# A change to a kernel

A Trainium2 kernel in raw Bass. Each change is traced through the code before it is run; then its result is given, and at the end why.

## The inputs

From the reference program:

~~~python
kernel_name = 'mk_audio_tower_d2_tok_audfeat512_r4_128af0'
~~~

The reference program's inputs, by name, type and shape:

~~~text
x: float32 [64, 125, 128]
L0_tok_Wl: float32 [124, 128]
L0_tok_bl: float32 [124]
L0_tok_bias: float32 [128]
L0_tok_Wc: float32 [512, 128, 31]
L0_tok_bc: float32 [512]
L0_tok_W2: float32 [128, 512]
L0_tok_b2: float32 [128]
L0_attn_wq: complex64 [8, 16, 16]
L0_attn_wk: complex64 [8, 16, 16]
L0_attn_wv: complex64 [8, 16, 16]
L0_attn_w1: complex64 [128, 128]
L0_attn_w2: complex64 [128, 128]
L0_attn_gn_scale: float32 [128]
L0_attn_gn_bias: float32 [128]
L0_ffn_Wg: float32 [128, 8]
L0_ffn_W1: float32 [8, 128, 512]
L0_ffn_b1: float32 [8, 512]
L0_ffn_W2: float32 [8, 512, 128]
L0_ffn_b2: float32 [8, 128]
L1_attn_Wq: float32 [128, 512]
L1_attn_Wkv: float32 [128, 1024]
L1_attn_Wo: float32 [512, 128]
L1_attn_mu: float32 [2, 8, 64]
L1_attn_gamma: float32 [128]
L1_attn_beta: float32 [128]
L1_ffn_gate_w: float32 [128, 16]
L1_ffn_gate_b: float32 [16]
L1_ffn_shared_w1: float32 [128, 192]
L1_ffn_shared_b1: float32 [192]
L1_ffn_shared_w2: float32 [96, 128]
L1_ffn_shared_b2: float32 [128]
L1_ffn_shared_act: float32 [5]
L1_ffn_expert_w1: float32 [16, 128, 192]
L1_ffn_expert_b1: float32 [16, 192]
L1_ffn_expert_w2: float32 [16, 96, 128]
L1_ffn_expert_b2: float32 [16, 128]
L1_ffn_expert_act: float32 [16, 5]
~~~

## The kernel

This version passes the check below. Parts that the changes do not touch are left out, as marked.

~~~python
import math
from contextlib import ExitStack
import numpy as np
import concourse.bass as bass
from concourse import mybir
F32 = mybir.dt.float32
F32R = mybir.dt.float32r
U32 = mybir.dt.uint32
ALU = mybir.AluOpType
ACT = mybir.ActivationFunctionType
AX = mybir.AxisListType
NB, T, C = 64, 125, 128
# ... lines 13 to 16 left out
S = T - KT + 1
SP = S + 1
GB = 4
NG = NB // GB
N = GB * SP
# ... lines 22 to 27 left out
E1, FI = 16, 96
# ... lines 29 to 46 left out
    for first, end in zip(starts, ends):
# ... lines 48 to 51 left out
        def sb(name, shape, dt=F32):
            return ctx.enter_context(nc.sbuf_tensor("a_" + name, shape, dt))
        def pb(name):
            return ctx.enter_context(nc.psum_tensor("a_" + name, [128, 512], F32))
        def sem(name):
            signals.append(sems.enter_context(nc.semaphore("a_" + name)))
            return signals[-1]
# ... lines 59 to 68 left out
        EARLY, HELD = (6, 4, 4), 4
# ... lines 70 to 87 left out
        at = [0]
# ... lines 89 to 101 left out
        at[0] = 0
# ... lines 103 to 115 left out
        s_raw = [sem(f"raw_in{s}") for s in range(WS)]
# ... lines 117 to 126 left out
        s_cmm, s_zc, s_ez, s_rz, s_z, s_omm, s_h = (
            sem("z_time"), sem("z_copied"), sem("z_exp"), sem("z_relu"), sem("z"), sem("out_product"),
            sem("h"))
# ... lines 130 to 561 left out
    def __init__(self, nc, ctx, sems, signals, name, ident, eps, p_t, p_x, rows=SP, tiles=GB):
        def sb(n, shape):
            return ctx.enter_context(nc.sbuf_tensor(f"{name}_{n}", shape, F32))
        def sem(n):
            signals.append(sems.enter_context(nc.semaphore(f"{name}_{n}")))
            return signals[-1]
        self.nc, self.ident, self.eps, self.p_t, self.p_x, self.rows, self.tiles = nc, ident, eps, p_t, p_x, rows, tiles
# ... lines 569 to 576 left out
        self.s_hg, self.s_t1, self.s_stats, self.s_mv = sem("hg"), sem("to_rows"), sem("stats"), sem("mean_var")
        self.s_held = sem("dve_waits")
        self.s_var, self.s_rstd, self.s_xn, self.s_t2, self.s_xT = (
            sem("var_eps"), sem("rstd"), sem("xn"), sem("to_columns"), sem("xT"))
    def copy_in(self, dve, g, src, view=lambda ap: ap):
        dve.wait_ge(self.s_t1, g)
        self.nc.vector.tensor_copy(view(self.hg[:, :]), src).then_inc(self.s_hg, 1)
    def to_rows(self, pe, g):
        pe.wait_ge(self.s_hg, g + 1)
        pe.wait_ge(self.s_xn, g)
        for n in range(self.tiles):
            last = self.nc.tensor.transpose(self.p_t[0:self.rows, n * 128:(n + 1) * 128],
                                            self.hg[:, n * self.rows:(n + 1) * self.rows], self.ident[:, :])
        last.then_inc(self.s_t1, 1)
    def statistics(self, dve, g, rows=None):
# ... lines 592 to 604 left out
    def inverse_root(self, pool, g):
        pool.wait_ge(self.s_var, g + 1)
        self.nc.gpsimd.tensor_tensor(self.rstd[:, :], self.var[:, :], self.power[:, :], ALU.pow).then_inc(self.s_rstd, 1)
# ... lines 608 to 615 left out
    def to_columns(self, pe, g):
        pe.wait_ge(self.s_xn, g + 1)
        for n in range(self.tiles):
            last = self.nc.tensor.transpose(self.p_x[:, n * self.rows:(n + 1) * self.rows], self.xn[:, n, :],
                                            self.ident[0:self.rows, 0:self.rows])
        last.then_inc(self.s_t2, 1)
# ... lines 622 to 624 left out
def phase_retention_and_first_mixture(nc, own_sems, sems, used, w, hT, ident, slots):
    own, signals = [], []
    with ExitStack() as ctx:
        def sb(name, shape, dt=F32):
            return ctx.enter_context(nc.sbuf_tensor("b_" + name, shape, dt))
        def pb(name):
            return ctx.enter_context(nc.psum_tensor("b_" + name, [128, 512], F32))
        def sem(name):
            own.append(own_sems.enter_context(nc.semaphore("b_" + name)))
            return own[-1]
        def fb(name, shape, dt=F32):
            return ctx.enter_context(nc.sbuf_tensor("c_" + name, shape, dt))
        def fsem(name):
            signals.append(sems.enter_context(nc.semaphore("c_" + name)))
            return signals[-1]
        ROWS, FG = 128, NB * SP // WIDE
# ... lines 641 to 671 left out
        p_t, p_y = pb("p_t"), pb("p_y")
        p_p = [pb("p_p0"), pb("p_p1")]
# ... lines 674 to 682 left out
        s_t3, s_u, s_prod, s_om, s_h = sem("yn_columns"), sem("u"), sem("gated"), sem("out_product"), sem("h")
# ... lines 684 to 686 left out
        FQ = E0 * NF
# ... lines 688 to 693 left out
        b1 = fb("b1", [128, FQ])
# ... lines 695 to 706 left out
        shares = [fb(f"shares{i}", [128, 2, WIDE]) for i in range(2)]
        gelu_in = [pool_a[:, 1024 * i:1024 * (i + 1)].rearrange("p (a n) -> p a n", a=2) for i in range(SLOTS)]
        hid = [pool_b[:, 1024 * i:1024 * (i + 1)].rearrange("p (a n) -> p a n", a=2) for i in range(SLOTS)]
        both = [pool_c[:, WIDE * i:WIDE * (i + 1)] for i in range(SLOTS)]
# ... lines 711 to 717 left out
        s_kept, s_spread = fsem("shares_in_dram"), fsem("shares_spread")
        s_up, s_sc, s_ge, s_bo, s_down = fsem("up"), fsem("scaled"), fsem("gelu"), fsem("both"), fsem("down")
        s_mixed, s_set, s_b2, s_b2b = fsem("h"), fsem("set"), fsem("b2_sum"), fsem("b2_both")
# ... lines 721 to 762 left out
        CONST, FCONST = 16 * 7, 16 * 3
# ... lines 764 to 841 left out
            def route(g):
                pe.wait_ge(fln.s_xT, g + 1)
                for n in range(GB):
                    last = nc.tensor.matmul(p_t[0:ROWS, n * E0:(n + 1) * E0], fln.xT[:, n * ROWS:(n + 1) * ROWS], wg[:, :],
                                            start=True, stop=True, skip_group_check=True)
                last.then_inc(s_route, 1)
# ... lines 848 to 947 left out
        def _(act):
# ... lines 949 to 970 left out
            def copy_x(g, s):
                if exists(g - 2):
                    act.wait_ge(s_gate, g - 1)
                ln.copy_out(act, g, xT[s])
            def copy_in(g):
                act.wait_ge(ln.s_t1, g)
                nc.scalar.copy(ln.hg[:, :], h_flat[:, bass.ds(g * N, N)]).then_inc(ln.s_hg, 1)
            def normalise(g):
                act.wait_ge(s_nmr, g + 1)
                act.wait_ge(ln.s_t2, g)
                for n in range(GB):
                    last = nc.scalar.activation(ln.xn[:, n, :], p_t[0:SP, n * 128:(n + 1) * 128], ACT.Identity,
                                                bias=nmr[:, n:n + 1], scale=ln.rstd[:, n:n + 1])
# ... lines 984 to 1041 left out
            def mix(g, s, before, after):
                for q in range(FQ):
                    act.wait_ge(s_sc, FQ * g + q + 1 + SLOTS)
                    act.wait_ge(s_bo, FQ * g + q + 1)
                    nc.scalar.activation(hid[q % SLOTS][:, :, :], gelu_in[q % SLOTS][:, :, :], ACT.Gelu,
                                         bias=b1[:, q:q + 1]).then_inc(s_ge, 1)
# ... lines 1048 to 1056 left out
        def _(pool):
# ... lines 1058 to 1073 left out
            def exp_gap(g):
                pool.wait_ge(s_gap, g + 1)
                nc.gpsimd.tensor_tensor(odds[:, :], euler[:, :], gap[:, :], ALU.pow).then_inc(s_odds, 1)
# ... lines 1077 to 1119 left out
        def _(dve):
# ... lines 1121 to 1123 left out
            def negative_mean(g):
                dve.wait_ge(ln.s_rstd, g + 1)
                if exists(g - 1):
                    dve.wait_ge(ln.s_xn, g)
                v.scalar_tensor_tensor(nmr[:, :], ln.mv[:, :, 0], -1.0, ln.rstd[:, :], ALU.mult, ALU.mult)\
                    .then_inc(s_nmr, 1)
# ... lines 1130 to 1149 left out
            def masks(g, n):
# ... lines 1151 to 1250 left out
            def scale(g, q, s):
# ... lines 1252 to 1256 left out
            def store_h(g, s):
                dve.wait_ge(s_down, FQ * (g + 1) + SLOTS)
                at = h_flat[:, bass.ds(g * WIDE, WIDE)]
                v.scalar_tensor_tensor(at, p_o[s][:, 0:WIDE], b2_both[:, :], at, ALU.add, ALU.add).then_inc(s_mixed, 1)
# ... lines 1261 to 1298 left out
class Routing:
    N, ROWS, NG, PG, HALVES, RX = WIDE, 128, NB * SP // WIDE, WIDE // NB, 128 // NB, 4
    FAR = 3.0e38
    def __init__(self, nc, ctx, sems, signals, hT, ident, slots, s_sent):
        def sb(name, shape, dt=F32):
            return ctx.enter_context(nc.sbuf_tensor("r_" + name, shape, dt))
        def sem(name):
            signals.append(sems.enter_context(nc.semaphore("r_" + name)))
            return signals[-1]
        N, ROWS, NG, RX = self.N, self.ROWS, self.NG, self.RX
# ... lines 1309 to 1311 left out
        self.before = sb("before", [128, 128])
# ... lines 1313 to 1342 left out
        self.par = sb("par", [FI, 5, E1 + 1])
        self.b1 = sb("b1", [FI, 2, E1 + 1])
# ... lines 1345 to 1354 stand in the diff
            sem("to_columns"), sem("xT"), sem("gate_logits"), sem("logit"), sem("top"), sem("gap"), sem("want"), sem("less"))
        self.s_hots, self.s_hot, self.s_upto, self.s_ranks, self.s_carry, self.s_rank, self.s_mine = (
# ... lines 1357 to 1363 stand in the diff
            sp.dma_start(dst, src).then_inc(self.s_const, 16)
        for dst, src in ((self.par[:, :, :], w["epar"]), (self.b1[:, :, :], w["eb1"]), (self.sw1[:, :], w["eS1"]),
# ... lines 1366 to 1381 stand in the diff
        return self.hT[:, :, p * self.PG:(p + 1) * self.PG].rearrange("p b (k n) -> p n k b", n=GB)
    def as_tokens(self, ap):
        return ap.rearrange("p (n k b) -> p n k b", n=GB, b=NB)
    def free(self, eng, p):
        if p >= self.RX:
            eng.wait_ge(self.s_sent[p % self.RX], 16 * 2 * GB * (p // self.RX))
    def copy_in(self, act, p):
        if p >= 2:
            act.wait_ge(self.s_t1, p - 1)
        self.nc.scalar.copy(self.as_tokens(self.hg[p % 2][:, :]), self.tokens(p)).then_inc(self.s_hg, 1)
    def rows(self, pe, p, bank):
        pe.wait_ge(self.s_hg, p + 1)
        for n in range(GB):
            last = self.nc.tensor.transpose(bank[0:self.ROWS, n * 128:(n + 1) * 128],
                                            self.hg[p % 2][:, n * self.ROWS:(n + 1) * self.ROWS], self.ident[:, :])
        last.then_inc(self.s_t1, 1)
    def keep_rows(self, act, p, bank):
        act.wait_ge(self.s_t1, p + 1)
        self.nc.scalar.copy(self.acc[:, p, :, :], bank[:, :].rearrange("p (n c) -> p n c", n=GB)).then_inc(self.s_kept, 1)
    def statistics(self, dve, p):
# ... lines 1402 to 1414 left out
    def inverse_root(self, pool, p):
        pool.wait_ge(self.s_var, p + 1)
        self.nc.gpsimd.tensor_tensor(self.rstd[:, :], self.var[:, :], self.power[:, :], ALU.pow).then_inc(self.s_rstd, 1)
    def normalise(self, eng, e, p):
# ... lines 1419 to 1425 left out
    def repeat_rows(self, eng, copy, p):
        x = self.rows_x[p % self.RX]
        eng.wait_ge(self.s_xn, p + 1)
        copy(x[:, 1, :, 0:128], x[:, 0, :, 0:128]).then_inc(self.s_dup, 1)
    def number_rows(self, eng, e, p):
        self.free(eng, p)
        e.tensor_copy(self.rows_x[p % self.RX][:, :, :, 129].bitcast(U32), self.ids[:, :, p * GB:(p + 1) * GB])\
            .then_inc(self.s_ids, 1)
    def columns(self, pe, p, bank):
        pe.wait_ge(self.s_xn, p + 1)
        for n in range(GB):
            last = self.nc.tensor.transpose(bank[:, n * self.ROWS:(n + 1) * self.ROWS], self.rows_x[p % self.RX][:, 0, n, 0:128],
                                            self.ident[0:self.ROWS, 0:self.ROWS])
        last.then_inc(self.s_t2, 1)
    def copy_x(self, act, p, bank):
        act.wait_ge(self.s_t2, p + 1)
        self.nc.scalar.copy(self.xT[p][:, :], bank[:, :]).then_inc(self.s_xT, 1)
    def route(self, pe, p, bank):
        pe.wait_ge(self.s_xT, p + 1)
        for n in range(GB):
            last = self.nc.tensor.matmul(bank[0:self.ROWS, n * E1:(n + 1) * E1], self.xT[p][:, n * self.ROWS:(n + 1) * self.ROWS],
                                         self.wg[:, :], start=True, stop=True, skip_group_check=True)
        last.then_inc(self.s_route, 1)
    def read_logits(self, dve, p, bank):
# ... lines 1450 to 1455 left out
    def choose(self, dve, p):
# ... lines 1457 to 1474 left out
    def masks(self, dve, p):
# ... lines 1476 to 1485 left out
    def hots_before(self, eng, e, p):
        eng.wait_ge(self.s_hots, p + 1)
        for n in range(1, GB):
            eng.wait_ge(self.s_upto, 4 * p + n)
            e.tensor_tensor(self.upto[:, n + 1, :], self.upto[:, n, :], self.hots[:, n, :], ALU.add)\
                .then_inc(self.s_upto, 1)
    def exp_gap(self, pool, p):
        pool.wait_ge(self.s_gap, p + 1)
        if p >= 1:
            pool.wait_ge(self.s_share, p)
        self.nc.gpsimd.tensor_tensor(self.odds[:, :], self.euler[:, :], self.gap[:, :], ALU.pow).then_inc(self.s_odds, 1)
    def prefix(self, pe, p, bank):
        pe.wait_ge(self.s_upto, 4 * p + 4)
        self.nc.tensor.matmul(bank[:, 0:E1], self.before[:, :], self.upto[:, GB, :], start=True, stop=True, skip_group_check=True)
        self.nc.tensor.matmul(bank[:, E1:2 * E1], self.ones[:, :], self.upto[:, GB, :], start=True, stop=True,
                              skip_group_check=True).then_inc(self.s_ranks, 1)
    def read_prefix(self, dve, p, bank):
# ... lines 1503 to 1510 left out
    def ranks(self, eng, e, p):
# ... lines 1512 to 1522 left out
    def places(self, dve, p):
# ... lines 1524 to 1530 left out
    def shares(self, dve, p):
# ... lines 1532 to 1539 left out
    def send(self, pool, p, which=range(2 * GB)):
# ... lines 1541 to 1545 left out
        for at in which:
# ... lines 1547 to 1550 left out
def phase_attention(nc, block, sems, used, w, hT, ident, r):
    signals = []
    with ExitStack() as ctx:
        def sb(name, shape, dt=F32):
            return ctx.enter_context(nc.sbuf_tensor("d_" + name, shape, dt))
        def pb(name, shape=(128, 512)):
            return ctx.enter_context(nc.psum_tensor("d_" + name, list(shape), F32))
        def sem(name):
            signals.append(sems.enter_context(nc.semaphore("d_" + name)))
            return signals[-1]
        PB = 4
        NSTEP = SP // PB
        M = PB * NB
        NT = PB // 2
        SCALE = AD ** -0.5
# ... lines 1566 to 1592 left out
        p_p = [pb("p_p0"), pb("p_p1")]
        p_t, p_w, p_pt, p_v = pb("p_t"), pb("p_w"), pb("p_pt"), pb("p_v")
        ln1 = Layernorm(nc, ctx, sems, signals, "d_ln1", ident, LN_EPS, p_t, p_t, rows=128, tiles=NT)
        ln2 = Layernorm(nc, ctx, sems, signals, "d_ln2", ident, LN_EPS, p_w, p_w, rows=128, tiles=NT)
        s_const, s_set, s_proj, s_q, s_k, s_v = (
            sem("const"), sem("set"), sem("projected"), sem("q"), sem("k"), sem("v"))
        s_qsq, s_ksq = sem("q_squares"), sem("k_squares")
        s_s, s_r0, s_dist, s_min, s_low, s_shift, s_exp, s_sum, s_inv, s_prob = (
            sem("scores"), sem("r0"), sem("dist"), sem("min"), sem("low"), sem("shifted"), sem("exp"),
            sem("sum"), sem("inv"), sem("prob"))
        s_held = sem("pe_waits")
        s_nmr = [sem("mean_rstd1"), sem("mean_rstd2")]
        s_pt, s_ptc, s_pv, s_vec, s_wo, s_res, s_y2, s_h = (
            sem("probT_made"), sem("probT"), sem("values"), sem("vec"), sem("out_product"), sem("x_kept"), sem("y2"),
            sem("h"))
        def columns(g):
            return hT[:, :, g * PB:(g + 1) * PB].rearrange("p n s -> p s n")
# ... lines 1610 to 1616 stand in the diff
            return slice(64 * a, 64 * a + 64)
        def exists(g):
            return 0 <= g < NSTEP
# ... lines 1620 to 1626 left out
        CONST = 16 * 8
        @block.tensor
        def _(pe):
# ... lines 1630 to 1669 left out
            def turn(g, t):
# ... lines 1671 to 1678 left out
            def apply(g, s, t):
# ... lines 1680 to 1704 left out
            def output(g):
# ... lines 1706 to 1715 left out
            def body(g, s):
# ... lines 1717 to 1754 left out
                if here:
                    if g >= 4:
                        pe.wait_ge(r.s_kept if g % 2 == 0 else r.s_xT, g // 2 - 1)
                    apply(g, s, 0)
                if last:
                    ln2.to_rows(pe, g - 1)
            ln1.to_rows(pe, 0)
            ln1.to_columns(pe, 0)
            pe.wait_ge(s_const, CONST)
            pe.wait_ge(r.s_const, r.CONST)
            pe.wait_ge(r.s_set, r.SET)
            for i in range(2 * NHP):
                project(0, i)
# ... lines 1768 to 1773 stand in the diff
                if hp == 0 and exists(g - 2):
                    act.wait_ge(s_s, NT * (g - 1))
                act.wait_ge(s_proj, 10 * g + 2 * hp + 1)
                nc.scalar.copy(qq[s][:, hp, :], p_p[0][:, 0:M]).then_inc(s_q, 1)
                act.wait_ge(s_q, NHP * g + hp + 1)
                nc.scalar.activation(q_sq[s][:, hp, :], qq[s][:, hp, :], ACT.Square).then_inc(s_qsq, 1)
            def key_squares(g, s, t):
                act.wait_ge(s_k, NHP * (g + 1))
                b = slice(2 * t, 2 * t + 2)
                for k in range(KINDS):
                    last = nc.scalar.activation(k_sq[s][:, b, :, k, :].rearrange("p b h j -> p (b h) j"),
                                                kk[s][:, b, :, k, :].rearrange("p b h j -> p (b h) j"), ACT.Square,
                                                scale=1.0 if k == 0 else 3.0 ** -0.5)
# ... lines 1787 to 1793 left out
            def copy_in(g):
                act.wait_ge(ln1.s_t1, g)
                nc.scalar.copy(by_position(ln1.hg[:, :]), columns(g)).then_inc(ln1.s_hg, 1)
            def normalise(ln, which, g):
                act.wait_ge(s_nmr[which], g + 1)
                act.wait_ge(ln.s_t2, g)
                for t in range(NT):
                    last = nc.scalar.activation(ln.xn[:, t, :], ln.p_t[:, t * 128:(t + 1) * 128], ACT.Identity,
                                                bias=nmr[which][:, t:t + 1], scale=ln.rstd[:, t:t + 1])
                last.then_inc(ln.s_xn, 1)
            def scale_y(g):
                act.wait_ge(ln2.s_t2, g + 1)
                if exists(g - 1):
                    act.wait_ge(s_h, g)
                nc.scalar.activation(y2[:, :], p_w[:, 0:M], ACT.Identity, bias=gb[:, 1:2], scale=gb[:, 0:1]).then_inc(s_y2, 1)
            def copy_x(g):
                if exists(g - 1):
                    act.wait_ge(s_proj, 10 * g)
                    act.wait_ge(s_res, g)
                ln1.copy_out(act, g)
            def relu(g, t):
                act.wait_ge(s_s, NT * g + t + 1)
                ps = p_s[:, :, :].rearrange("p b (h k j) -> p (b h) k j", h=NHP, k=KINDS)
                nc.scalar.activation(r0[t][:, :, :, :].rearrange("p b h j -> p (b h) j"), ps[:, :, 0, :], ACT.Relu,
                                     scale=-1.0).then_inc(s_r0, 1)
# ... lines 1819 to 1821 left out
            def probs_out(g, t):
                i = NT * g + t
                act.wait_ge(s_pt, i + 1)
                if t > 0 or exists(g - 1):
                    act.wait_ge(s_pv, i)
                nc.scalar.copy(probT[:, :, :], p_pt[:, :].rearrange("p (h i) -> p h i", h=NHP)).then_inc(s_ptc, 1)
            def vec_out(g, t):
# ... lines 1829 to 1835 left out
            def body(g, s):
# ... lines 1837 to 1868 left out
                if here:
                    probs_out(g, 0)
# ... lines 1871 to 1873 left out
                if here:
                    vec_out(g, 0)
# ... lines 1876 to 1881 stand in the diff
                    normalise(ln1, 0, g + 2)
            copy_in(0)
            normalise(ln1, 0, 0)
            copy_in(1)
            copy_x(0)
            for hp in range(NHP):
                queries(0, 0, hp)
            for t in range(NT):
                key_squares(0, 0, t)
# ... lines 1891 to 1896 stand in the diff
            nc.gpsimd.memset(ln2.power[:, :], -0.5).then_inc(s_set, 1)
            r.fill(pool)
            clear_runs(pool, used)
            pool.wait_ge(s_set, 2)
            ln1.inverse_root(pool, 0)
            ln1.inverse_root(pool, 1)
            def routing(g):
# ... lines 1904 to 1907 left out
                else:
# ... lines 1909 to 1917 left out
                    if p >= 1:
                        r.ranks(pool, nc.gpsimd, p - 1)
            pool.wait_ge(r.s_set, r.SET)
            pool.wait_ge(r.s_const, r.CONST)
            def body(g, s):
                if g >= 4:
                    routing(g)
                if exists(g + 2):
                    ln1.inverse_root(pool, g + 2)
# ... lines 1927 to 1932 stand in the diff
            wide = [128, 2 * NHP, 64]
# ... lines 1934 to 1972 left out
            def residual(g, s):
                dve.wait_ge(s_wo, g + 1)
                dve.wait_ge(s_res, g + 1)
                if exists(g - 1):
                    dve.wait_ge(ln2.s_t1, g)
                v.tensor_tensor(ln2.hg[:, :], p_w[:, 0:M], x_res[s][:, :], ALU.add).then_inc(ln2.s_hg, 1)
# ... lines 1979 to 1983 left out
            def store_h(g):
                dve.wait_ge(s_y2, g + 1)
                at = columns(g)
                v.tensor_tensor(at, by_position(y2[:, :]), at, ALU.add).then_inc(s_h, 1)
            def negative_mean(ln, which, g):
                dve.wait_ge(ln.s_rstd, g + 1)
                if exists(g - 1):
                    dve.wait_ge(ln.s_xn, g)
                v.scalar_tensor_tensor(nmr[which][:, :], ln.mv[:, :, 0], -1.0, ln.rstd[:, :], ALU.mult, ALU.mult)\
                    .then_inc(s_nmr[which], 1)
# ... lines 1994 to 2005 left out
            def body(g, s):
# ... lines 2007 to 2033 left out
                if last:
                    residual(g - 1, 1 - s)
                if exists(g + 2):
                    ln1.statistics(dve, g + 2)
# ... lines 2038 to 2041 left out
                if exists(g + 2):
# ... lines 2043 to 2048 stand in the diff
            dve.wait_ge(r.s_const, r.CONST)
            dve.wait_ge(r.s_set, r.SET)
            v.tensor_copy(r.carry[:, :], r.first[:, :]).then_inc(r.s_carry, 1)
            keep(0, 0)
            for hp in range(NHP):
                keys(0, 0, hp)
# ... lines 2055 to 2060 stand in the diff
    PG = WIDE // NB
    HALVES = ROWS // NB
    signals = []
    with ExitStack() as ctx:
        def sb(name, shape, dt=F32):
            return ctx.enter_context(nc.sbuf_tensor("e_" + name, shape, dt))
        def pb(name):
            return ctx.enter_context(nc.psum_tensor("e_" + name, [128, 512], F32))
# ... lines 2069 to 2093 stand in the diff
        passed = sb("passed", [MAXB, E1])
        held = sb("held", [MAXB, E1])
# ... lines 2096 to 2099 left out
        wb = [sb(f"wb{i}", [128, WROW]) for i in range(RL)]
# ... lines 2101 to 2105 left out
        bact = [sb(f"bact{i}", [HIDR, BLK]) for i in range(RA)]
        by = [sb(f"by{i}", [128, 128]) for i in range(RY)]
        RF, AT = 4, 4
        yb = [sb(f"yb{i}", [ROWS, GB, 2, 128]) for i in range(RF)]
# ... lines 2110 to 2117 stand in the diff
        s_tab, s_more = sem("table"), sem("table_part")
        s_load = [sem(f"block_in{i}") for i in range(RL)]
# ... lines 2120 to 2122 left out
        s_yb = [sem(f"y_in{i}") for i in range(RF)]
        s_sum, s_fin, s_out = sem("first_sum"), sem("finished"), sem("stored")
# ... lines 2125 to 2132 stand in the diff
                first = g * PG + k * GB
                many = min(GB, S - first)
                eng.dma_start(out[:, first:first + many, :], acc[k * NB:(k + 1) * NB, g, 0:many, :]).then_inc(s_out, 16)
        @block.sync
# ... lines 2137 to 2148 stand in the diff
            why = "the counts of all tokens bound the number of blocks"
            def load_rows(k, at):
# ... lines 2151 to 2188 left out
        def _(pe):
# ... lines 2190 to 2218 left out
            def turn(k):
                i = k % RL
                pe.wait_ge(s_load[i], 32 * (k // RL + 1))
                if k >= 2:
                    pe.wait_ge(s_bx, k - 1)
                nc.tensor.transpose(q_x[k % 2][:, 0:BLK], xb[i][:, 0:128], ident[:, :]).then_inc(s_bt, 1)
# ... lines 2225 to 2232 left out
            def down(k):
                i = k % RL
                pe.wait_ge(s_ba, k + 1)
                if k >= 2:
                    pe.wait_ge(s_by, k - 1)
# ... lines 2238 to 2254 stand in the diff
            for g in range(1, EARLY):
                if g + 1 < EARLY:
# ... lines 2257 to 2260 left out
            pe.wait_ge(s_tab, TABLE)
            pe.wait_ge(r.s_carry, 2 * NG + 1)
            pe.wait_ge(s_sclipu, EARLY)
# ... lines 2264 to 2279 left out
        def _(act):
            def shared_silu(g):
# ... lines 2282 to 2284 left out
                nc.scalar.activation(sswish[:, :], sgate[:, :], ACT.Silu, bias=prm[:, SLOPEB, E1:E1 + 1],
                                     scale=prm[:, SLOPE, E1:E1 + 1]).then_inc(s_ssw, 1)
            def keep(g):
                act.wait_ge(s_sdown, g + 1)
                nc.scalar.copy(acc[:, g, :, :], p_a[:, :].rearrange("p (n c) -> p n c", n=GB)).then_inc(s_acc, 1)
            def block_x(k):
# ... lines 2291 to 2293 left out
                nc.scalar.copy(xbT[k % RB][:, :], q_x[k % 2][:, 0:BLK]).then_inc(s_bx, 1)
            def block_silu(k):
                i = k % RL
                act.wait_ge(s_bg, k + 1)
                if k >= RB:
                    act.wait_ge(s_ba, k - RB + 1)
# ... lines 2300 to 2313 stand in the diff
                shared_silu(g)
                if g > 0:
                    keep(g - 1)
            keep(EARLY - 1)
# ... lines 2318 to 2339 left out
        def _(pool):
            def send_back(k):
                pool.wait_ge(s_by, k + 1)
                nc.gpsimd.indirect_dma_start(
# ... lines 2344 to 2356 stand in the diff
        @block.vector
        def _(dve):
            v = nc.vector
            def clip_gate(g, bank):
# ... lines 2361 to 2363 left out
                v.tensor_scalar(sgate[:, :], bank[0:FI, 0:N], prm[:, HIG, E1:E1 + 1], prm[:, LOG, E1:E1 + 1], ALU.min, ALU.max)\
# ... lines 2365 to 2371 left out
            def shared_clip(g):
                clip_gate(g, p_g)
                clip_lift(g, p_u)
            def shared_act(g):
                dve.wait_ge(s_ssw, g + 1)
                dve.wait_ge(s_sclipu, g + 1)
                if g >= 1:
# ... lines 2379 to 2432 stand in the diff
            r.ranks(dve, v, NG - 1)
            r.places(dve, NG - 1)
            r.shares(dve, NG - 1)
            shared_clip(1)
            dve.wait_ge(r.s_carry, 2 * NG + 1)
            v.tensor_tensor(count[:, :], carry[:, :], first[:, :], ALU.subtract).then_inc(s_tab, 1)
# ... lines 2439 to 2441 left out
            v.tensor_tensor(more[:, :, :], count[0:MAXB, :].unsqueeze(2).to_broadcast([MAXB, E1, PERE]),
                            number[:, 1:1 + PERE].unsqueeze(1).to_broadcast([MAXB, E1, PERE]), ALU.is_gt).then_inc(s_tab, 1)
            dve.wait_ge(s_tab, 2)
            v.tensor_reduce(need[0][:, E1:2 * E1], more[:, :, :], AX.X, ALU.add).then_inc(s_tab, 1)
            for i, d in enumerate((1, 2, 4, 8)):
                dve.wait_ge(s_tab, 3 + i)
                src, dst = need[i % 2], need[1 - i % 2]
                v.tensor_tensor(dst[:, E1:2 * E1], src[:, E1:2 * E1], src[:, E1 - d:2 * E1 - d], ALU.add).then_inc(s_tab, 1)
            dve.wait_ge(s_tab, 7)
            ends = need[0][:, E1:2 * E1]
            v.tensor_scalar(passed[:, :], ends, number[:, 0:1], None, ALU.is_le).then_inc(s_more, 1)
            dve.wait_ge(s_more, 1)
            v.tensor_reduce(which[:, :], passed[:, :], AX.X, ALU.add)
            v.tensor_tensor(held[:, :], passed[:, :], ends, ALU.mult).then_inc(s_more, 1)
            dve.wait_ge(s_more, 2)
            v.tensor_reduce(starts[:, :], held[:, :], AX.X, ALU.max)
            v.scalar_tensor_tensor(place[:, 1:2], which[:, :], float(PERE), number[:, 0:1], ALU.mult, ALU.add)
            v.tensor_scalar(place[:, 0:1], which[:, :], float(E1 - 1), None, ALU.min).then_inc(s_more, 1)
            dve.wait_ge(s_more, 3)
            v.tensor_tensor(place[:, 1:2], place[:, 1:2], starts[:, :], ALU.subtract).then_inc(s_more, 1)
# ... lines 2462 to 2467 stand in the diff
            def block_clip(k):
                i, bank = k % RL, q_gu[k % 2]
                def limit(j):
                    return wb[i][0:FI, PR + j:PR + j + 1]
# ... lines 2472 to 2474 left out
                v.tensor_scalar(bgate[k % RB][:, :], bank[0:FI, 0:BLK], limit(HIG), limit(LOG), ALU.min, ALU.max).then_inc(s_bg, 1)
                v.tensor_scalar(bup[k % RB][:, :], bank[0:FI, BLK:2 * BLK], limit(HIU), limit(LOU), ALU.min, ALU.max).then_inc(s_bu, 1)
# ... lines 2477 to 2504 left out
def layouts(x):
# ... lines 2506 to 2559 left out
    d["aWo"] = f(np.asarray(x["L1_attn_Wo"]).reshape(NHP, 128, C).transpose(1, 0, 2))
    d["amu"] = f(np.asarray(x["L1_attn_mu"]).reshape(2, NHP, 128).transpose(2, 0, 1))
    d["agb"] = f(np.stack([x["L1_attn_gamma"], x["L1_attn_beta"]], 1))
    head = np.arange(128) // 64
    d["neg_half"] = np.where(head[:, None] == head[None, :], -0.5, 0.0).astype(np.float32)
    d["q_rows"] = f(np.broadcast_to(np.repeat([-0.5, -1.5], 64).astype(np.float32), (128, 128)))
    stacked = {n: np.concatenate([x["L1_ffn_expert_" + n], np.asarray(x["L1_ffn_shared_" + n])[None]])
# ... lines 2567 to 2574 stand in the diff
    d["eb1"] = f(stacked["b1"].reshape(E1 + 1, FI, 2).transpose(1, 2, 0))
    d["ebefore"] = np.triu(np.ones((128, 128), np.float32), 1)
    place = np.arange(2 * NB * SP).reshape(NB * SP // WIDE, 128, GB, 2)
    d["eids"] = f(place.astype(np.uint32).transpose(1, 3, 0, 2).reshape(128, 2, -1))
    d["efirst"] = f(np.broadcast_to(np.arange(E1, dtype=np.float32) * NB * SP, (128, E1)))
    steps = np.broadcast_to(float(BLK) * np.arange(PERE), (MAXB, PERE))
    d["enumber"] = f(np.concatenate([np.arange(MAXB)[:, None], steps], 1).astype(np.float32))
    d["mask"] = f(np.tile(np.where((pos >= 0) & (pos < T), 0.0, MASKED).astype(np.float32), (1, HK)))
    return d
def build(nc, w, out):
    with ExitStack() as ctx:
        hT = ctx.enter_context(nc.sbuf_tensor("hT", [C, NB, SP], F32))
        ident = ctx.enter_context(nc.sbuf_tensor("identity", [128, 128], F32))
# ... lines 2588 to 2615 left out
~~~

## The check

Each version is built for the chip and then run in the instruction-level simulator with its race detector on. The run must end, and the outputs must be finite and agree with the reference within bounds. A version can fail by a data race, a semaphore race, a deadlock, NaN or inf, wrong values, a read of memory that it has not written, or a refusal by the build. The simulator fills memory that was never written with NaN and refuses most reads of bytes that still belong to an earlier tile. The race detector takes semaphore waits and drains, with what follows from them, as order. Queue order serves between TensorE's matmuls and transposes, except in the row-tile case below; on another engine it does not order a compute instruction's write after an earlier compute instruction's read, whatever the distance. It also counts as data races, when nothing orders them, two engines on one PSUM bank and 32-partition quadrant, reads included; two matmuls from different row tiles of one tiling mode into one bank and quadrant; and two Pool instructions in which different Q7 cores both read or both write the same 16 partitions, the cores being counted from each operand's start partition. A wait on an engine's compute instruction covers its earlier compute instructions. Most reads of SBUF or PSUM bytes last written under another tensor's name are refused, padding included.

## Change 1, to the kernel above

~~~diff
--- before.py
+++ after.py
@@ -1345,10 +1345,18 @@
         self.sw1 = sb("sw1", [128, 2 * FI])
         self.sw2 = sb("sw2", [FI + 1, 128])
         self.number = sb("number", [MAXB, 1 + PERE])
+        self.prm = sb("prm", [FI, 8, E1 + 1])
+        self.tiny = sb("tiny", [FI, E1 + 1])
+        self.inv = sb("inv", [FI, E1 + 1])
+        self.raw_abs = sb("raw_abs", [FI, 2, E1 + 1])
+        self.raw_exp = sb("raw_exp", [FI, 2, E1 + 1])
+        self.raw_pos = sb("raw_pos", [FI, 2, E1 + 1])
+        self.clamp = sb("clamp", [FI, 2, E1 + 1])
+        self.sact = sb("sact", [FI + 1, N])
         self.pos = [sb(f"pos{i}", [ROWS, 2 * GB], U32) for i in range(RX)]
         self.s_const, self.s_set, self.s_hg, self.s_t1, self.s_kept = (
             sem("const"), sem("set"), sem("hg"), sem("to_rows"), sem("rows_kept"))
-        self.s_par = sem("parameters_in")
+        self.s_par, self.s_raw, self.s_prm = sem("parameters_in"), sem("clamps_raw"), sem("parameters_made")
         self.s_stats, self.s_mv, self.s_var, self.s_rstd, self.s_xn, self.s_dup, self.s_ids = (
             sem("stats"), sem("mean_var"), sem("var_eps"), sem("rstd"), sem("xn"), sem("xn_again"), sem("row_numbers"))
         self.s_t2, self.s_xT, self.s_route, self.s_logit, self.s_top, self.s_gap, self.s_want, self.s_less = (
@@ -1357,7 +1365,9 @@
             sem("hots"), sem("hot"), sem("hots_upto"), sem("ranks"), sem("carry"), sem("rank"), sem("mine"))
         self.s_posf, self.s_pos, self.s_odds, self.s_total, self.s_first, self.s_share = (
             sem("posf"), sem("pos"), sem("odds"), sem("total"), sem("first_share"), sem("share"))
-    CONST, SET, PARAMETERS = 16 * 5, 8, 16 * 5
+    CONST, SET, PARAMETERS, MADE = 16 * 5, 9, 16 * 5, 7
+    SMALLEST = 2.0 ** -40
+    HIG, LOG, HIU, LOU, SLOPE, SLOPEB, LIFT, SCALE = range(8)
     def load(self, sp, w):
         for dst, src in ((self.wg[:, :], w["eWg"]), (self.gate_b[:, :], w["egb"].partition_broadcast(self.ROWS)),
                          (self.before[:, :], w["ebefore"]), (self.ids[:, :, :], w["eids"]), (self.first[:, :], w["efirst"])):
@@ -1366,16 +1376,48 @@
                          (self.sw2[:, :], w["eS2"]), (self.number[:, :], w["enumber"])):
             sp.dma_start(dst, src).then_inc(self.s_par, 16)
     def attention_over(self, eng):
-        eng.wait_ge(self.s_ranks, self.NG - 2)
-        eng.wait_ge(self.s_hg, self.NG)
-        eng.wait_ge(self.s_carry, 2 * (self.NG - 2) + 1)
-        eng.wait_ge(self.s_mine, self.NG - 2)
+        eng.wait_ge(self.s_t1, self.NG)
+        eng.wait_ge(self.s_kept, self.NG)
+        eng.wait_ge(self.s_logit, self.NG - 1)
+        eng.wait_ge(self.s_rstd, self.NG - 1)
+    def raw_clamps(self, act):
+        a = self.nc.scalar
+        act.wait_ge(self.s_par, self.PARAMETERS)
+        a.activation(self.raw_abs[:, :, :], self.par[:, 3:5, :], ACT.Abs).then_inc(self.s_raw, 1)
+        act.wait_ge(self.s_raw, 1)
+        a.activation(self.raw_exp[:, :, :], self.raw_abs[:, :, :], ACT.Exp, scale=-1.0).then_inc(self.s_raw, 1)
+        act.wait_ge(self.s_raw, 2)
+        a.activation(self.raw_abs[:, :, :], self.raw_exp[:, :, :], ACT.Ln, bias=1.0).then_inc(self.s_raw, 1)
+    def make_parameters(self, dve):
+        v, par, b1, prm, tiny, s_prm = self.nc.vector, self.par, self.b1, self.prm, self.tiny, self.s_prm
+        dve.wait_ge(self.s_par, self.PARAMETERS)
+        v.tensor_scalar(self.raw_pos[:, :, :], par[:, 3:5, :], 0.0, None, ALU.max)
+        v.scalar_tensor_tensor(tiny[:, :], par[:, 0, :], -1.0, par[:, 0, :], ALU.mult, ALU.max).then_inc(s_prm, 1)
+        v.tensor_tensor(prm[:, self.LIFT, :], b1[:, 1, :], par[:, 2, :], ALU.add)
+        dve.wait_ge(s_prm, 1)
+        v.tensor_scalar(tiny[:, :], tiny[:, :], self.SMALLEST, self.SMALLEST, ALU.is_lt, ALU.mult).then_inc(s_prm, 1)
+        dve.wait_ge(s_prm, 2)
+        v.tensor_tensor(prm[:, self.SLOPE, :], par[:, 0, :], tiny[:, :], ALU.add).then_inc(s_prm, 1)
+        dve.wait_ge(s_prm, 3)
+        v.reciprocal(self.inv[:, :], prm[:, self.SLOPE, :]).then_inc(s_prm, 1)
+        v.tensor_tensor(prm[:, self.SLOPEB, :], prm[:, self.SLOPE, :], b1[:, 0, :], ALU.mult)
+        dve.wait_ge(s_prm, 4)
+        v.tensor_tensor(prm[:, self.SCALE, :], par[:, 1, :], self.inv[:, :], ALU.mult)
+        dve.wait_ge(self.s_raw, 3)
+        v.tensor_tensor(self.clamp[:, :, :], self.raw_pos[:, :, :], self.raw_abs[:, :, :], ALU.add).then_inc(s_prm, 1)
+        dve.wait_ge(s_prm, 5)
+        v.tensor_tensor(prm[:, self.HIG:self.LOU:2, :], self.clamp[:, :, :], b1[:, :, :], ALU.subtract)
+        v.scalar_tensor_tensor(prm[:, self.LOG:self.SLOPE:2, :], self.clamp[:, :, :], -1.0, b1[:, :, :], ALU.mult, ALU.subtract)\
+            .then_inc(s_prm, 1)
+        dve.wait_ge(s_prm, 6)
+        v.tensor_scalar(self.sw2[0:FI, :], self.sw2[0:FI, :], prm[:, self.SCALE, E1:E1 + 1], None, ALU.mult).then_inc(s_prm, 1)
     def fill(self, pool):
         g = self.nc.gpsimd
         g.memset(self.power[:, :], -0.5).then_inc(self.s_set, 1)
         g.memset(self.euler[:, :], math.e).then_inc(self.s_set, 1)
         g.memset(self.ones[:, :], 1.0).then_inc(self.s_set, 1)
         g.memset(self.upto[:, 0, :], 0.0).then_inc(self.s_set, 1)
+        g.memset(self.sact[FI:FI + 1, :], 1.0).then_inc(self.s_set, 1)
         for far in (*self.want1, *self.want2):
             g.memset(far[:, :, :], self.FAR).then_inc(self.s_set, 1)
     def tokens(self, p):
@@ -1610,7 +1652,7 @@
         def by_position(ap):
             return ap.rearrange("p (s n) -> p s n", s=PB)
         def steps(eng, body):
-            for g in range(NSTEP + 2):
+            for g in range(NSTEP):
                 body(g, g % 2)
         QUARTERS = [(b, a) for b in range(2) for a in range(2)]
         def half(a):
@@ -1768,6 +1810,20 @@
             values(0)
             norm_rows(1)
             steps(pe, body)
+            end, s = NSTEP - 1, (NSTEP - 1) % 2
+            turn(end, 1)
+            r.rows(pe, r.NG - 2, p_t)
+            r.route(pe, r.NG - 3, p_p[0])
+            apply(end, s, 1)
+            ln2.to_columns(pe, end - 1)
+            output(end)
+            ln2.to_rows(pe, end)
+            r.prefix(pe, r.NG - 3, p_p[1])
+            ln2.to_columns(pe, end)
+            r.columns(pe, r.NG - 2, p_t)
+            pe.wait_ge(r.s_logit, r.NG - 2)
+            r.route(pe, r.NG - 2, p_p[0])
+            r.rows(pe, r.NG - 1, p_t)
         @block.scalar
         def _(act):
             def queries(g, s, hp):
@@ -1876,6 +1932,8 @@
                 if g >= 3 and g % 2 == 1:
                     act.wait_ge(s_h, g - 1)
                     r.copy_in(act, g // 2 - 1)
+                if g == 1:
+                    r.raw_clamps(act)
                 if ahead:
                     key_squares(g + 1, 1 - s, 1)
                 if exists(g + 2):
@@ -1891,6 +1949,19 @@
             values_out(0, 0)
             normalise(ln1, 0, 1)
             steps(act, body)
+            end = NSTEP - 1
+            probs_out(end, 1)
+            normalise(ln2, 1, end - 1)
+            r.keep_rows(act, r.NG - 2, p_t)
+            vec_out(end, 1)
+            scale_y(end - 1)
+            normalise(ln2, 1, end)
+            scale_y(end)
+            r.copy_x(act, r.NG - 2, p_t)
+            act.wait_ge(s_h, NSTEP)
+            r.copy_in(act, r.NG - 1)
+            r.repeat_rows(act, nc.scalar.copy, r.NG - 2)
+            r.keep_rows(act, r.NG - 1, p_t)
         @block.gpsimd
         def _(pool):
             nc.gpsimd.memset(ln1.power[:, :], -0.5).then_inc(s_set, 1)
@@ -1927,6 +1998,13 @@
                 if exists(g - 1):
                     ln2.inverse_root(pool, g - 1)
             steps(pool, body)
+            r.send(pool, r.NG - 4, range(0, 3))
+            r.exp_gap(pool, r.NG - 3)
+            r.send(pool, r.NG - 4, range(3, 5))
+            ln2.inverse_root(pool, NSTEP - 1)
+            r.send(pool, r.NG - 4, range(5, 6))
+            r.inverse_root(pool, r.NG - 2)
+            r.send(pool, r.NG - 4, range(6, 2 * GB))
         @block.vector
         def _(dve):
             v = nc.vector
@@ -2043,6 +2121,8 @@
                     negative_mean(ln1, 0, g + 2)
                 if last:
                     ln2.statistics(dve, g - 1)
+                if g == 1:
+                    r.make_parameters(dve)
             ln1.statistics(dve, 0)
             negative_mean(ln1, 0, 0)
             dve.wait_ge(s_const, CONST)
@@ -2055,6 +2135,27 @@
             ln1.statistics(dve, 1)
             negative_mean(ln1, 0, 1)
             steps(dve, body)
+            end = NSTEP - 1
+            r.places(dve, r.NG - 4)
+            r.shares(dve, r.NG - 4)
+            negative_mean(ln2, 1, end - 1)
+            r.read_logits(dve, r.NG - 3, p_p[0])
+            r.choose(dve, r.NG - 3)
+            store_h(end - 1)
+            residual(end, end % 2)
+            r.masks(dve, r.NG - 3)
+            r.hots_before(dve, v, r.NG - 3)
+            ln2.statistics(dve, end)
+            r.statistics(dve, r.NG - 2)
+            negative_mean(ln2, 1, end)
+            r.read_prefix(dve, r.NG - 3, p_p[1])
+            r.ranks(dve, v, r.NG - 3)
+            r.normalise(dve, v, r.NG - 2)
+            r.number_rows(dve, v, r.NG - 2)
+            store_h(end)
+            r.places(dve, r.NG - 3)
+            r.shares(dve, r.NG - 3)
+            r.read_logits(dve, r.NG - 2, p_p[0])
     return signals
 def phase_second_mixture(nc, block, sems, w, ident, out, slots, s_sent, s_back, r):
     N, ROWS, NG = WIDE, 128, NB * SP // WIDE
@@ -2069,25 +2170,16 @@
         def sem(name):
             signals.append(sems.enter_context(nc.semaphore("e_" + name)))
             return signals[-1]
-        SMALLEST = 2.0 ** -40
         UP, DN, PR, WROW = FI, 2 * FI, 2 * FI + 128, 2 * FI + 128 + 8
-        HIG, LOG, HIU, LOU, SLOPE, SLOPEB, LIFT, SCALE = range(8)
+        HIG, LOG, HIU, LOU, SLOPE, SLOPEB, LIFT, SCALE = r.HIG, r.LOG, r.HIU, r.LOU, r.SLOPE, r.SLOPEB, r.LIFT, r.SCALE
         RL, RA, RB, RY, RX = 16, 4, 3, len(s_back), r.RX
         acc, xT, first, carry = r.acc, r.xT, r.first, r.carry
-        par, b1, sw1, sw2, number = r.par, r.b1, r.sw1, r.sw2, r.number
+        prm, sact, sw1, sw2, number = r.prm, r.sact, r.sw1, r.sw2, r.number
         HIDR = FI + 1
         blob = sb("blob", [128, E1, WROW])
-        prm = sb("prm", [FI, 8, E1 + 1])
-        tiny = sb("tiny", [FI, E1 + 1])
-        inv = sb("inv", [FI, E1 + 1])
-        raw_abs = sb("raw_abs", [FI, 2, E1 + 1])
-        raw_exp = sb("raw_exp", [FI, 2, E1 + 1])
-        raw_pos = sb("raw_pos", [FI, 2, E1 + 1])
-        clamp = sb("clamp", [FI, 2, E1 + 1])
         sgate = sb("sgate", [FI, N])
         sup = sb("sup", [FI, N])
         sswish = sb("sswish", [FI, N])
-        sact = sb("sact", [HIDR, N])
         count = sb("count", [ROWS, E1])
         more = sb("more", [MAXB, E1, PERE])
         need = [sb(f"need{i}", [MAXB, 2 * E1]) for i in range(2)]
@@ -2110,8 +2202,7 @@
         p_t, p_x, p_l, p_r = pb("p_t"), pb("p_x"), pb("p_l"), pb("p_r")
         p_g, p_u, p_a, p_s = pb("p_g"), pb("p_u"), pb("p_a"), pb("p_s")
         q_x, q_gu, q_y = [p_t, p_x], [p_g, p_u], [p_l, p_r]
-        s_w, s_b2in, s_set, s_par, s_prm, s_prep, s_blob = (
-            sem("weights_in"), sem("b2_in"), sem("set"), sem("par"), sem("prm"), sem("prepared"), sem("blob_out"))
+        s_w, s_prep, s_blob = sem("weights_in"), sem("prepared"), sem("blob_out")
         s_sup, s_sclip, s_sclipu, s_ssw, s_sact, s_sdown, s_acc = (
             sem("shared_up"), sem("shared_gate"), sem("shared_lift"), sem("shared_swish"), sem("shared_act"),
             sem("shared_down"), sem("acc"))
@@ -2125,8 +2216,8 @@
         again = nc.dram_tensor("e_again", (2 * NB * SP, 128), F32, kind="Internal").ap()
         weights = nc.dram_tensor("e_weights", (E1, 128, WROW), F32, kind="Internal").ap()
         blocks = slots.rearrange("(b p) c -> b p c", p=BLK)
-        TABLE, SET = 9, 2 + RA
-        EARLY, PACE = 7, 18
+        TABLE = 9
+        EARLY, PACE = 6, 18
         def store(eng, g):
             eng.wait_ge(s_fin, g + 1)
             for k in range(HALVES):
@@ -2137,12 +2228,9 @@
         def _(sp):
             r.attention_over(sp)
             sp.dma_start(blob[:, :, 0:DN], w["eW1"]).then_inc(s_w, 16)
-            sp.dma_start(blob[0:FI, :, DN:PR], w["eW2"]).then_inc(s_w, 16)
-            sp.wait_ge(s_set, SET)
-            sp.dma_start(blob[FI:HIDR, :, DN:PR], w["eb2"]).then_inc(s_b2in, 16)
+            sp.dma_start(blob[:, :, DN:WROW], w["eW2"]).then_inc(s_w, 16)
             sp.wait_ge(s_w, 32)
-            sp.wait_ge(s_b2in, 16)
-            sp.wait_ge(s_prep, 2)
+            sp.wait_ge(s_prep, 1)
             sp.dma_start(weights.rearrange("e p c -> p e c"), blob[:, :, :]).then_inc(s_blob, 16)
             sp.wait_ge(s_blob, 16)
             sp.wait_ge(s_tab, TABLE)
@@ -2238,17 +2326,12 @@
                 nc.tensor.matmul(q_y[k % 2][:, 0:128], bact[k % RA][:, :], wb[i][0:HIDR, DN:PR], start=True, stop=True,
                                  skip_group_check=True).then_inc(s_bd, 1)
             r.attention_over(pe)
-            r.rows(pe, NG - 1, p_t)
-            r.route(pe, NG - 2, p_l)
-            pe.wait_ge(r.s_par, r.PARAMETERS)
             shared_up(0)
+            r.prefix(pe, NG - 2, p_r)
             r.columns(pe, NG - 1, p_x)
-            pe.wait_ge(r.s_logit, NG - 1)
             r.route(pe, NG - 1, p_l)
-            r.prefix(pe, NG - 2, p_r)
             shared_up(1)
-            pe.wait_ge(s_set, SET)
-            pe.wait_ge(s_prep, 1)
+            pe.wait_ge(r.s_prm, r.MADE)
             shared_down(0)
             pe.wait_ge(r.s_carry, 2 * (NG - 1) + 1)
             r.prefix(pe, NG - 1, p_r)
@@ -2300,14 +2383,7 @@
                 nc.scalar.activation(bswish[k % RB][:, :], bgate[k % RB][:, :], ACT.Silu,
                                      bias=wb[i][0:FI, PR + SLOPEB:PR + SLOPEB + 1], scale=wb[i][0:FI, PR + SLOPE:PR + SLOPE + 1])\
                     .then_inc(s_bs, 1)
-            r.keep_rows(act, NG - 1, p_t)
             r.attention_over(act)
-            act.wait_ge(r.s_par, r.PARAMETERS)
-            nc.scalar.activation(raw_abs[:, :, :], par[:, 3:5, :], ACT.Abs).then_inc(s_par, 1)
-            act.wait_ge(s_par, 1)
-            nc.scalar.activation(raw_exp[:, :, :], raw_abs[:, :, :], ACT.Exp, scale=-1.0).then_inc(s_par, 1)
-            act.wait_ge(s_par, 2)
-            nc.scalar.activation(raw_abs[:, :, :], raw_exp[:, :, :], ACT.Ln, bias=1.0).then_inc(s_par, 1)
             r.copy_x(act, NG - 1, p_x)
             r.repeat_rows(act, nc.scalar.copy, NG - 1)
             for g in range(EARLY):
@@ -2344,13 +2420,13 @@
                     out=again, out_offset=bass.IndirectOffsetOnAxis(ap=xb[k % RL][:, 129:130].bitcast(U32), axis=0),
                     in_=by[k % RY][:, :], in_offset=None, bounds_check=2 * NB * SP - 1, oob_is_err=False)\
                     .then_inc(s_back[k % RY], 16)
-            r.send(pool, NG - 3, range(0, 3))
+            r.send(pool, NG - 3, range(0, GB))
             r.inverse_root(pool, NG - 1)
             r.exp_gap(pool, NG - 2)
-            r.send(pool, NG - 3, range(3, 2 * GB))
-            r.send(pool, NG - 2, range(0, GB))
+            r.send(pool, NG - 3, range(GB, 2 * GB))
+            r.send(pool, NG - 2, range(0, 6))
             r.exp_gap(pool, NG - 1)
-            r.send(pool, NG - 2, range(GB, 2 * GB))
+            r.send(pool, NG - 2, range(6, 2 * GB))
             r.send(pool, NG - 1)
             for k in range(MAXB):
                 send_back(k)
@@ -2379,54 +2455,25 @@
                     dve.wait_ge(s_sdown, g)
                 v.scalar_tensor_tensor(sact[0:FI, :], sup[:, :], prm[:, LIFT, E1:E1 + 1], sswish[:, :], ALU.add, ALU.mult)\
                     .then_inc(s_sact, 1)
-            r.places(dve, NG - 3)
-            r.shares(dve, NG - 3)
+            r.choose(dve, NG - 2)
             r.statistics(dve, NG - 1)
-            r.read_logits(dve, NG - 2, p_l)
-            r.choose(dve, NG - 2)
             r.masks(dve, NG - 2)
             r.hots_before(dve, v, NG - 2)
             r.normalise(dve, v, NG - 1)
             r.number_rows(dve, v, NG - 1)
             r.attention_over(dve)
-            v.memset(blob[FI:128, :, DN:WROW], 0.0).then_inc(s_set, 1)
-            v.memset(sact[FI:HIDR, :], 1.0).then_inc(s_set, 1)
-            for a in bact:
-                v.memset(a[FI:HIDR, :], 1.0).then_inc(s_set, 1)
-            dve.wait_ge(r.s_par, r.PARAMETERS)
-            dve.wait_ge(s_set, SET)
-            v.tensor_scalar(raw_pos[:, :, :], par[:, 3:5, :], 0.0, None, ALU.max)
-            v.scalar_tensor_tensor(tiny[:, :], par[:, 0, :], -1.0, par[:, 0, :], ALU.mult, ALU.max).then_inc(s_prm, 1)
-            v.tensor_tensor(prm[:, LIFT, :], b1[:, 1, :], par[:, 2, :], ALU.add)
-            dve.wait_ge(s_prm, 1)
-            v.tensor_scalar(tiny[:, :], tiny[:, :], SMALLEST, SMALLEST, ALU.is_lt, ALU.mult).then_inc(s_prm, 1)
-            dve.wait_ge(s_prm, 2)
-            v.tensor_tensor(prm[:, SLOPE, :], par[:, 0, :], tiny[:, :], ALU.add).then_inc(s_prm, 1)
-            dve.wait_ge(s_prm, 3)
-            v.reciprocal(inv[:, :], prm[:, SLOPE, :]).then_inc(s_prm, 1)
-            v.tensor_tensor(prm[:, SLOPEB, :], prm[:, SLOPE, :], b1[:, 0, :], ALU.mult)
-            dve.wait_ge(s_prm, 4)
-            v.tensor_tensor(prm[:, SCALE, :], par[:, 1, :], inv[:, :], ALU.mult)
-            dve.wait_ge(s_par, 3)
-            v.tensor_tensor(clamp[:, :, :], raw_pos[:, :, :], raw_abs[:, :, :], ALU.add).then_inc(s_prm, 1)
-            dve.wait_ge(s_prm, 5)
-            v.tensor_tensor(prm[:, HIG:LOU:2, :], clamp[:, :, :], b1[:, :, :], ALU.subtract)
-            v.scalar_tensor_tensor(prm[:, LOG:SLOPE:2, :], clamp[:, :, :], -1.0, b1[:, :, :], ALU.mult, ALU.subtract)\
-                .then_inc(s_prm, 1)
-            dve.wait_ge(s_prm, 6)
-            v.tensor_copy(blob[0:FI, :, PR:WROW].rearrange("p e j -> p j e"), prm[:, :, 0:E1])
-            v.tensor_scalar(sw2[0:FI, :], sw2[0:FI, :], prm[:, SCALE, E1:E1 + 1], None, ALU.mult).then_inc(s_prep, 1)
-            shared_clip(0)
             r.read_prefix(dve, NG - 2, p_r)
             r.ranks(dve, v, NG - 2)
             r.places(dve, NG - 2)
             r.shares(dve, NG - 2)
+            shared_clip(0)
             r.read_logits(dve, NG - 1, p_l)
             r.choose(dve, NG - 1)
             r.masks(dve, NG - 1)
             r.hots_before(dve, v, NG - 1)
             shared_act(0)
             dve.wait_ge(s_w, 32)
+            v.tensor_copy(blob[0:FI, :, PR:WROW].rearrange("p e j -> p j e"), prm[:, :, 0:E1])
             v.tensor_tensor(blob[0:FI, :, DN:PR], blob[0:FI, :, DN:PR],
                             prm[:, SCALE, 0:E1].unsqueeze(2).to_broadcast([FI, E1, 128]), ALU.mult).then_inc(s_prep, 1)
             r.read_prefix(dve, NG - 1, p_r)
@@ -2462,6 +2509,8 @@
             shared_act(1)
             dve.wait_ge(s_more, 5)
             v.tensor_copy(table[:, 0:MAXB], p_l[0:2, 0:MAXB]).then_inc(s_tab, 2)
+            for a in bact:
+                v.memset(a[FI:HIDR, :], 1.0)
             for g in range(2, EARLY):
                 shared_clip(g)
                 shared_act(g)
@@ -2567,8 +2616,10 @@
                for n in ("b1", "act")}
     d["eWg"], d["egb"] = f(x["L1_ffn_gate_w"]), f(x["L1_ffn_gate_b"])
     d["eW1"] = f(np.asarray(x["L1_ffn_expert_w1"]).reshape(E1, C, FI, 2).transpose(1, 0, 3, 2).reshape(C, E1, 2 * FI))
-    d["eW2"] = f(np.asarray(x["L1_ffn_expert_w2"]).transpose(1, 0, 2))
-    d["eb2"] = f(np.asarray(x["L1_ffn_expert_b2"])[None])
+    second = np.zeros((128, E1, 128 + 8), np.float32)
+    second[0:FI, :, 0:128] = np.asarray(x["L1_ffn_expert_w2"]).transpose(1, 0, 2)
+    second[FI, :, 0:128] = np.asarray(x["L1_ffn_expert_b2"])
+    d["eW2"] = second
     d["eS1"] = f(np.asarray(x["L1_ffn_shared_w1"]).reshape(C, FI, 2).transpose(0, 2, 1).reshape(C, 2 * FI))
     d["eS2"] = f(np.concatenate([x["L1_ffn_shared_w2"], np.asarray(x["L1_ffn_shared_b2"])[None]]))
     d["epar"] = f(np.broadcast_to(stacked["act"].T[None], (FI, 5, E1 + 1)))
~~~

### Trace

1. The hunks, in order.
- `Routing.__init__` gains `prm`, `tiny`, `inv`, `raw_*`, `clamp`, `sact`, and the semaphores `s_raw`, `s_prm`.
- `SET` goes from 8 to 9, and `MADE = 7` is new.
- `attention_over` now waits on `s_t1` NG, `s_kept` NG, `s_logit` NG-1, `s_rstd` NG-1. `raw_clamps` and `make_parameters` move here. `fill` gains a Pool memset of `sact[96:97]`.
- `steps` runs `NSTEP` trips instead of `NSTEP + 2`, and PE, ACT, Pool and DVE get written tails.
- `raw_clamps` and `make_parameters` are called at `g == 1`.
- The second mixture drops its own parameter tensors and `s_set`, `s_b2in`, `s_par`, `s_prm`. `EARLY` becomes 6.
- One DMA fills `blob[:, :, DN:WROW]` from a padded `eW2`. The PE, ACT, Pool and DVE openings are reordered, and the `bact` memsets move later without an increment.

2. Sizes. `PG = WIDE // NB` and `tokens` splits it as `(k n)` with n = 4 and `HALVES` = 2, so PG = 8 and WIDE = 512. With `PB = 4`, NSTEP = 2·NG. Group p covers attention steps 2p and 2p+1.

3. Counts. `fill` has 4 memsets, the new one, and `want1`/`want2`. The old 8 implies 4 of those, so 9 agrees. `make_parameters` increments `s_prm` at `tiny`, `tiny`, `SLOPE`, `inv`, `clamp`, `LOG`, `sw2`: 7, equal to `MADE`. `s_prep` now has one increment, and SP waits for 1. The memset of `sact` starts at partition 96, a quadrant start.

4. Inside `make_parameters`. `raw_pos` has no increment, but `wait_ge(s_prm, 1)` waits on a later instruction and covers it. `SCALE` is covered by `wait_ge(s_prm, 5)`, `HIG` by the wait for 6. `Ln` overwrites `raw_abs` after `wait_ge(s_raw, 2)`, which closes the read by `Exp`. DVE reads it after `wait_ge(self.s_raw, 3)`, and ACT's three steps wait only on the DMA and themselves, so no cycle forms.

5. The removed `pe.wait_ge(r.s_par, r.PARAMETERS)`. PE reads `sw1` in `shared_up(0)` after `attention_over`, which waits on `s_kept` NG. That copy on ACT follows `act.wait_ge(self.s_par, PARAMETERS)` at g = 1, so the DMA is ordered. `shared_down(0)` reads `sw2` after `wait_ge(r.s_prm, MADE)` and `sact` row 96 after `pe.wait_ge(r.s_set, r.SET)`.

6. `p_t` in the tail, PE against ACT. Order on PE: `rows(NG-2)`, `columns(NG-2)`, `rows(NG-1)`.
- Does `columns(NG-2)` overwrite before `keep_rows(NG-2)` has read? PE first runs `ln2.to_columns(end)`, waiting `ln2.s_xn` ≥ NSTEP. ACT's `normalise(ln2, 1, end)` gives that and comes after `keep_rows(NG-2)`, so the read is covered.
- Does `rows(NG-1)` overwrite before `copy_x(NG-2)` has read? `route(NG-2)` waits `s_xT` ≥ NG-1 first. That closes it.
- DVE readers: `statistics` and `normalise` of `r` take no bank argument; their bodies are left out.

7. `p_p[0]`. `route(NG-2)` waits `s_logit` ≥ NG-2, the increment of `read_logits(NG-3)`, so the bank is free. `p_p[1]`: `prefix(NG-3)` waits `s_upto` ≥ 4(NG-3)+4, given by `hots_before(NG-3)` on DVE, whose waits are on `s_hots` and `s_upto`.

8. `p_w` is both banks of `ln2` and the target of `output`. PE order: `to_columns(end-1)`, `output(end)`, `to_rows(end)`, `to_columns(end)`. `scale_y(end-1)` reads `p_w` after `s_t2` ≥ end. The waits in `output` are left out. `to_rows(end)` waits `s_hg`, so `residual(end)` has read. On DVE `store_h(end-1)` precedes `residual(end)` and waits `s_y2`, so `scale_y(end-1)` is also done by then. `to_columns(end)` waits `s_xn`, closing ACT's read.

9. Is there a cycle in the tails? ACT `vec_out(end, 1)` needs `apply(end, s, 1)`, which on PE sits behind `rows(NG-2)` and `route(NG-3)`. The last loop trip g = 2NG-1 runs `copy_in(g // 2 - 1)` = NG-2, so `s_hg` ≥ NG-1 is met. `copy_x(NG-3)` is not in the tail, so it lies in the loop. DVE `statistics(NG-2)` feeds Pool `inverse_root(NG-2)`, which feeds DVE `normalise(NG-2)`. Ahead of it Pool runs `send(NG-4)` after `places(NG-4)` and `exp_gap(NG-3)` after `choose(NG-3)` and `s_share` ≥ NG-3. All of these come early on DVE. `store_h(end)` needs `scale_y(end)`, which ACT reaches before `wait_ge(s_h, NSTEP)`. `free(NG-2)` waits for group NG-6, already sent. No cycle shows in the printed lines.

10. Coverage per group. `prefix`, `read_prefix` and `ranks` run for NG-3 in the tail, then NG-2 and NG-1. `places` and `shares` run for NG-4 and NG-3, then NG-2 and NG-1. `send` covers 0..8 for each group. The old second mixture began at `rows(NG-1)`, `route(NG-2)`, `places(NG-3)`; each now stands in a tail once.

11. Do the phase's `d_` buffers and banks rest before the `e_` names take their bytes? The four waits name PE's last instruction `rows(NG-1)`, ACT's last `keep_rows(NG-1)` and DVE's last `read_logits(NG-2)`. For Pool they name `r.inverse_root(NG-2)`, which follows `ln2.inverse_root(NSTEP-1)`; the later sends are called on `r` with no `d_` operand. Before `attention_over(dve)`, DVE touches only `r` tensors. Pool's first `e_` access follows `wait_ge(s_by, k + 1)`.

12. Can `attention_over(pe)` block what DVE needs before its own call? `normalise(NG-1)` needs `inverse_root(NG-1)` on Pool, behind `send(NG-3, 0..4)`, whose `places(NG-3)` ran in the tail. No PE work of the new phase is needed. Afterwards `read_prefix(NG-2)` needs `prefix(NG-2)`, which follows `shared_up(0)` and waits on `hots_before(NG-2)`, already issued.

13. `blob`. `DN:WROW` is 136 columns, matching `128 + 8`; in the first 128 columns rows 0:96 hold `w2` and row 96 holds `b2`, and the rest is zero, so every byte is written. DVE writes `PR:WROW` after `wait_ge(s_w, 32)`, two DMAs at full count. The copy has no increment, but the following `tensor_tensor` raises `s_prep` and covers it before the store to `weights`.

14. The `bact` memsets write partition 96 with no increment. Does `down(k)` read row 96 unordered? It waits `pe.wait_ge(s_ba, k + 1)`. The incrementing line is left out. ACT's `block_silu` waits on `s_ba` before rewriting `bswish`, as a wait on its reader; the like product `shared_act` is a two-tensor DVE instruction. The block work follows the memsets on DVE, and a wait on a later DVE instruction covers the earlier ones. That product writes rows 0:96, apart from row 96.

15. Space. About 3 KiB a partition (`sact` 2 KiB, the rest about 1.2 KiB) moves into the longer-lived context. The total cannot be formed.

16. Weighing. No printed line shows a fault. The riskiest new access is `rows(NG-1)` and `columns(NG-2)` reusing `p_t`, closed by `wait_ge(self.s_xT, p + 1)` in `route` and `wait_ge(self.s_xn, g + 1)` in `to_columns`. Next comes the unsignalled `bact` memset, closed by `wait_ge(s_ba, k + 1)`. Waits in the left-out bodies of `output`, `ranks` and `read_prefix` leave a race possible. The forecast is a pass.

Verdict before the run: it passes the check (chance of passing: 62 in 100).

### Result

The version failed with a data race.

~~~text
RaceCondition: Serialization hazard (Pool instruction with Q7 core 6 writing SBUF partitions 96-111 then Pool instruction with Q7 core 0 writing SBUF partitions 96-111): the earlier instruction is Pool instruction #472 and engine Pool is only synchronized with Pool instructions through #466 when the current instruction issues; two Q7 cores both reading, or both writing, the same 16 SBUF partitions at the same time can corrupt data and hang the Pool engine (seen on trn2 hardware). Make the Pool engine wait for the earlier instruction's completion before it issues the current one.
Earlier instruction:
I-18288 :  PL Memset out=[dt.float32@r_upto_set:[[80, 128], [1, 16]]] mode=Const constant=0  update:S[r_set]++1
Current instruction:
I-18289 :  PL Memset out=[dt.float32@r_sact_set+49152:[[512, 1], [1, 512]]] mode=Const constant=1065353216  update:S[r_set]++1
~~~

## Trying a fix

The message names Pool #472, the memset of `r_upto`, in which core 6 of 128 partitions writes 96-111, then the memset of `r_sact`, whose operand starts at partition `FI` = 96, so that core 0 serves 96-111. Queue order does not hold one Q7 core back for another; Pool is synchronized only through #466. The added `g.memset(self.sact[FI:FI + 1, :], 1.0)` set it off. The mirror of the slip stands right below: the `want` memsets, likely starting at partition 0, would put core 6 on the same partitions beside core 0. The repair tried here puts a completion wait on each side. Four increments of `s_set` precede the new memset and it is the fifth, so the waits are for 4 and 5. The `bact` memsets run on DVE and need none.

~~~diff
--- before.py
+++ after.py
@@ -1418,5 +1418,7 @@
         g.memset(self.ones[:, :], 1.0).then_inc(self.s_set, 1)
         g.memset(self.upto[:, 0, :], 0.0).then_inc(self.s_set, 1)
+        pool.wait_ge(self.s_set, 4)
         g.memset(self.sact[FI:FI + 1, :], 1.0).then_inc(self.s_set, 1)
+        pool.wait_ge(self.s_set, 5)
         for far in (*self.want1, *self.want2):
             g.memset(far[:, :, :], self.FAR).then_inc(self.s_set, 1)
~~~

Each wait counts only increments of earlier Pool memsets, so neither can block, and the next increment is ordered after the wait. `SET` stays 9 and no space is added. Both neighbours of the partition-96 memset are then complete or held back. The remaining risk is a second fault hidden by this early stop: the new tails and reordered openings have not run yet, and several waits there stand in left-out bodies. Chance of passing: 69 in 100.

The patched version passed the check.

The run confirms that the added waits suffice and that no further fault stood behind this one in the simulator; the patched version was not run on a chip. The patch cures the fault and keeps the whole change, giving up only overlap between Q7 cores at two points. Neither wait was tested alone. The second rests on a guess at the left-out shapes of `want1` and `want2`, whose full slices do start at partition 0.

## Why change 1 failed

The deciding rule comes from the check's description: two unordered Pool instructions race when different Q7 cores write the same 16 partitions. It goes by partitions, not bytes, so it holds although the tensors differ. Before the change this row was written on DVE, with `v.memset(sact[FI:HIDR, :], 1.0)`, so the printed memsets of `fill` had no neighbour that started at partition 96.

The message reports corruption and hangs on trn2.

The trace in hindsight. Step 3 reached the line and closed it on legality alone: "The memset of `sact` starts at partition 96, a quadrant start." It counted the increments (9, correct) and step 5 ordered the later PE read, but no step looked at the memset's neighbours on Pool.

The printed text was enough. `FI` is 96, the check's description counts cores from each operand's start partition, and `fill` holds increments but no wait. `self.upto[:, GB, :]` is the moving operand against `before`, shaped `[128, 128]`, so `upto` spans 128 partitions.

Step 16's "No printed line shows a fault" is therefore false, and its ranking of `p_t` and the `bact` memsets missed the new Pool write. Those lines stand unchanged in the patched version. The counts in steps 2, 3, 13 and 15 hold on recount.

To carry over. When a change adds or moves a Pool compute instruction, number the Q7 cores from each operand's start partition for it and for the Pool instructions before and after it. Operands with different start partitions are the ones to compare, whichever of the two is new. If different cores both write, or both read, the same 16 partitions, look for a semaphore wait or a drain that orders the two, even where the tensors differ.
